# A change to a kernel

A Trainium2 kernel in raw Bass. Each change is traced through the code before it is run; then its result is given, and at the end why.

## The inputs

From the reference program:

~~~python
kernel_name = 'mk_sandwich_d1_jaxref_r4_f5bb2b'
~~~

The reference program's inputs, by name, type and shape:

~~~text
L0_attn_x: float32 [8, 512, 256]
L0_attn_Wqk_t: float32 [256, 256]
L0_attn_Wv_t: float32 [256, 256]
L0_attn_Wo_t: float32 [256, 256]
L0_attn_tau_t: float32 [16, 1, 1]
L0_attn_Wqk_c: float32 [256, 256]
L0_attn_Wv_c: float32 [256, 256]
L0_attn_Wo_c: float32 [256, 256]
L0_attn_tau_c: float32 [8, 1, 1]
L0_attn_ln1_w: float32 [256]
L0_attn_ln1_b: float32 [256]
L0_attn_ln2_w: float32 [256]
L0_attn_ln2_b: float32 [256]
L0_attn_gamma1: float32 [256]
L0_attn_gamma2: float32 [256]
L0_ffn_w_router: float32 [256, 8]
L0_ffn_w1: float32 [8, 256, 1024]
L0_ffn_b1: float32 [8, 1024]
L0_ffn_w2: float32 [8, 1024, 256]
L0_ffn_b2: float32 [8, 256]
~~~

## The kernel

This version passes the check below. Parts that the changes do not touch are left out, as marked.

~~~python
import math
import struct
from contextlib import ExitStack
import numpy as np
import concourse.bass as bass
from concourse import mybir
B, N, D = 8, 512, 256
H, DH = 16, 16
CH, CDH = 8, 32
NE, HID = 8, 1024
EPS = 1e-5
P = 128
C = N // P
KC = D // P
TOK = B * N
SUB = 256
HALVES = SUB // P
SUBTILES = (2 * TOK + NE * (SUB - 1)) // SUB
# ... lines 19 to 24 left out
ROW = D + 4
W1ROW = (D + 1) * HID // P
W2ROW = HID * D // P + D
GROUPS = H // 4
SETS = 2 * GROUPS
UNITS = 4 * SETS
KA = 102
PRE_USES, POST_USES, LATE_USES = 7, 18, 4
# ... lines 33 to 39 stand in the diff
                      ("iota8", 4 * NE), ("region", 4 * NE), ("token", B * C), ("steps", NE * STEPS_E),
                      ("before", VE * VE), ("regions", VE), ("expert_steps", VE), ("unit", SUBTILES),
# ... lines 42 to 46 left out
VEC = {}
_at = 0
for _name, _width in [("gamma1", D), ("gamma2", D), ("tau_t", H), ("tau_c", 2), ("ln1_w", KC), ("ln1_b", KC),
                      ("ln2_w", KC), ("ln2_b", KC), ("router", KC * NE)]:
# ... lines 51 to 61 stand in the diff
    do.update(own)
    def body(b, par, att=True, early=False, pre=False, post=False, late=False, first=False):
        for pos in range(2 * SETS):
            if att:
                do["att"](b, par, pos, first)
# ... lines 67 to 83 left out
    do["drain"](B - 1, 1)
    body(B, 0, att=False, post=True, late=True)
    body(B + 1, 1, att=False, late=True)
def at_least(eng, sem, value):
    if not isinstance(value, int) or value > 0:
        eng.wait_ge(sem, value)
def wait_alone(eng, sem, value, spare):
    eng.wait_ge(sem, value)
    eng.sem_inc(spare, 1)
class Chain:
    def __init__(self, eng, sem, per):
        self.eng, self.sem, self.per, self.n, self.b = eng, sem, per, 0, 0
# ... lines 96 to 98 left out
    def at(self, b):
        assert self.n in (0, self.per), (self.n, self.per)
        self.b, self.n = b, 0
    def wait(self, spare=None):
        self.eng.wait_ge(self.sem, self.b * self.per + self.n)
        if spare is not None:
            self.eng.sem_inc(spare, 1)
def program(nc, x, weights, vecs, consts, experts1, experts2, out):
    f32, bf16, i32, u32 = mybir.dt.float32, mybir.dt.bfloat16, mybir.dt.int32, mybir.dt.uint32
    ACT, ALU, AX = mybir.ActivationFunctionType, mybir.AluOpType, mybir.AxisListType
    ds = bass.ds
    IND = bass.IndirectOffsetOnAxis
    qs = nc.dram_tensor("q_parts", (KC, 3, DH, H // KC, N), bf16, kind="Internal").ap()
    ns = nc.dram_tensor("norm_parts", (3, H, N), bf16, kind="Internal").ap()
    rows = nc.dram_tensor("expert_rows", (NE * TOK, ROW), f32, kind="Internal").ap()
    ys = nc.dram_tensor("choice_rows", (2 * TOK + SUBTILES * SUB, D), f32, kind="Internal").ap()
    outer = ExitStack()
    with outer:
# ... lines 117 to 120 left out
        sb, _, sem = make(outer)
        alone = sem("alone")
        X = sb("X", [P, B * C, D], f32)
        KT = sb("KT", [P, NCONST], f32)
        COUNT = sb("COUNT", [P, C + 1, NE], f32)
# ... lines 126 to 143 left out
        def stats(v, chain, src, st, mv, var, signal):
            v.sem_inc(alone, 1)
            for c in range(C):
                chain.did(v.bn_stats(st[:, c, :], src(c)))
            chain.wait(alone)
            for c in range(C):
                chain.did(v.bn_aggr(mv[:, c, :], st[:, c, :]))
            chain.wait()
            v.tensor_scalar_add(var, mv[:, :, 1], EPS).then_inc(signal, 1)
        STATS = 2 * C
        mix = ExitStack()
        with mix:
# ... lines 156 to 163 left out
            SM = sb("SM", [P, 4, 2, C], f32)
            Z1 = sb("Z1", [P, C, D], f32)
            XT = sb("XT", [P, KC, N], f32)
            QF = sb("QF", [P, KC, N], f32)
            QR = sb("QR", [P, KC, N], f32)
            QP = sb("QP", [P, KC, 3, N], bf16)
# ... lines 170 to 172 left out
            OPA = sb("OPA", [KA, 2, 8 * N], bf16)
            OPB = sb("OPB", [KA, 2, 8 * N], bf16)
            VA = sb("VA", [P, 2, C, H, 32], f32)
            E = sb("E", [P, 2, 4, 2, N], f32)
            OT = sb("OT", [P, GROUPS, N], f32)
            ON = sb("ON", [P, C, D], f32)
            REC = sb("REC", [P, C, H], f32)
            OTN = sb("OTN", [P, KC, N], f32)
            ST2 = sb("ST2", [P, C, 6], f32)
# ... lines 182 to 188 stand in the diff
            LX = sb("LX", [P, 2, CDH], f32)
            LS = sb("LS", [P, 4, 2], f32)
            AT = sb("AT", [P, 2, P], f32)
# ... lines 192 to 194 left out
            ZERO = sb("ZERO", [P, C * ROW], f32)
# ... lines 196 to 202 left out
            PX = sb("PX", [P, 2, C, NE], f32)
# ... lines 204 to 208 left out
            PA = pb("PA", [P, N], f32)
# ... lines 210 to 214 left out
            setup_done, setup_pool, early_links = sem("setup_done"), sem("setup_pool"), sem("early_links")
            pre_links, post_links = sem("pre_links"), sem("post_links")
            z1_ready, rs_ready = sem("z1_ready"), sem("rs_ready")
            qf_ready, sq_ready, qp_ready, np_ready = sem("qf_ready"), sem("sq_ready"), sem("qp_ready"), sem("np_ready")
            pre_full, pre_free = sem("pre_full"), sem("pre_free")
            post_full = sem("post_full")
# ... lines 221 to 227 stand in the diff
                                                              sem("lx_ready"), sem("at_ready"))
            mb_ready, we_ready, z3_ready, z3t_ready = sem("mb_ready"), sem("we_ready"), sem("z3_ready"), sem("z3t_ready")
            lg_ready, pr_ready, oh_ready, slot_ready = sem("lg_ready"), sem("pr_ready"), sem("oh_ready"), sem("slot_ready")
            table_links = sem("table_links")
            rows_clear, x1_ready, x1_links = sem("rows_clear"), sem("x1_ready"), sem("x1_links")
            half_ready = sem("half_ready")
            sent, rows_free = sem("sent"), sem("rows_free")
            HALF = sb("HALF", [P, 2, C], f32)
            WARM = sb("WARM", [P, C], f32)
            var1_ready, root1_ready = sem("var1_ready"), sem("root1_ready")
# ... lines 238 to 257 stand in the diff
                return PA[:, :]
            block = mix.enter_context(nc.Block())
            @block.sync
            def _(sp):
                xv = x.rearrange("(b p c) e -> b p c e", p=P, c=C)
                sp.dma_start(X[:, 0:C, :], xv[0]).then_inc(x_loaded, 16)
                sp.dma_start(VV[:, :], vecs).then_inc(v_loaded, 16)
                sp.dma_start(KT[:, :], consts).then_inc(v_loaded, 16)
                sp.dma_start(W[:, :, :, :], weights.rearrange("p (w k n) -> p w k n", w=6, k=KC)).then_inc(w_loaded, 16)
                for b in range(1, B):
                    sp.dma_start(X[:, C * b:C * b + C, :], xv[b]).then_inc(x_rest, 16)
# ... lines 269 to 297 stand in the diff
                    store_norms(b)
                    load(b, 0)
                do["sq"] = sq
                schedule(sp, do)
            @block.gpsimd
            def _(pool):
                g = nc.gpsimd
                pool.sem_inc(rows_free, 1)
                two_ones = struct.unpack("<f", struct.pack("<I", 0x3F803F80))[0]
# ... lines 307 to 321 stand in the diff
                        pool.wait_ge(qf_ready, KC * b + m + 1)
                        g.tensor_tensor(SQ[:, m, :], QF[:, m, :], QF[:, m, :], ALU.mult).then_inc(sq_ready, 1)
                    return step
                do["qk0"], do["qk1"] = qk(0), qk(1)
                def residual(b, par):
# ... lines 327 to 329 left out
                    g.tensor_copy(mus, MU[:, ds(C * b, C)]).then_inc(x1_links, 1)
                    g.tensor_copy(rss, RS[:, ds(C * b, C)]).then_inc(x1_links, 1)
# ... lines 332 to 338 left out
                def prefix(b, par):
                    pool.wait_ge(rows_clear, 16 * (b + 1))
                    wait_alone(pool, slot_ready, b + 1, alone)
                    for c in range(C):
                        for k in range(2):
                            g.indirect_dma_start(out=rows, out_offset=IND(ap=SLOT[:, k, c:c + 1], axis=0),
                                                 in_=PAY[:, c, :], in_offset=None).then_inc(sent, 16)
                    pool.wait_ge(sent, 16 * 2 * C * (b + 1))
                    pool.sem_inc(rows_free, 1)
# ... lines 348 to 354 stand in the diff
                        rest_of_setup()
                do["norm1"] = norm1
                def root(b, n):
                    pool.wait_ge(var2_ready, 3 * b + n + 1)
                    g.tensor_tensor(SM2[:, 3, :], SM2[:, 0, :], HALF[:, 0, :], ALU.pow).then_inc(root2_ready, 1)
                def proj(b, par):
                    root(b, 0)
# ... lines 362 to 369 stand in the diff
                a = nc.scalar
# ... lines 371 to 374 left out
                def take(b, j):
                    act.wait_ge(pre_full, PRE_USES * b + j + 1)
# ... lines 377 to 381 left out
                def xt(k):
                    def step(b, par):
                        take(b, k)
                        affine(XT[:, k, :], bank(b, k), vec("ln1_w")[:, k:k + 1], vec("ln1_b")[:, k:k + 1]).then_inc(pre_free, 1)
                    return step
                do["xt0"], do["xt1"] = xt(0), xt(1)
                def qk(m):
                    def step(b, par):
                        take(b, 2 + m)
# ... lines 391 to 397 stand in the diff
                do["qk0"], do["qk1"] = qk(0), qk(1)
                def vv(i):
                    def step(b, par):
                        take(b, 5 + i)
                        at_least(act, pv_done, SETS * (b - 1))
                        if isinstance(b, int) and b == 0:
                            act.wait_ge(setup_pool, 6)
                        a.copy(VA[:, par, 2 * i:2 * i + 2, :, 0:DH],
                               PA[:, :].rearrange("p (c h d) -> p c h d", c=2, h=H)).then_inc(pre_free, 1)
                    return step
                do["v0"], do["v1"] = vv(0), vv(1)
                def sq(b, par):
# ... lines 410 to 417 stand in the diff
                        a.copy(OTN[:, m, :], takep(b, 4 + m)).then_inc(post_free[m], 1)
                do["ontok"] = ontok
                def x2t(b, par):
                    for k in range(KC):
                        affine(X2T[:, k, :], takep(b, 8 + k), vec("ln2_w")[:, k:k + 1], vec("ln2_b")[:, k:k + 1]
                               ).then_inc(post_free[k], 1)
                do["x2t"] = x2t
                def qkc(b, par):
# ... lines 426 to 428 left out
                do["qkc"] = qkc
                def mixc(b, par):
                    a.copy(MB[:, :, :], takep(b, 14).rearrange("p (k e) -> p k e", k=2)).then_inc(post_free[0], 1)
                do["mix"] = mixc
                def weff(b, par):
# ... lines 434 to 445 stand in the diff
                    if first and pos == 0:
                        act.wait_ge(setup_done, 1)
                    if pos % 2 == 0:
                        at_least(act, pv_done, SETS * b + s - 1)
# ... lines 450 to 456 left out
                def evacuate(b, g):
                    act.wait_ge(pv_done, SETS * b + 2 * g + 2)
                    if g == 0:
                        at_least(act, post_full, POST_USES * (b - 1) + C)
                    a.copy(OT[:, g, :], PO[:, :]).then_inc(po_read, 1)
# ... lines 462 to 468 left out
                do["drain"] = lambda b, par: evacuate(b, GROUPS - 1)
                def soft_c(b, par):
                    act.wait_ge(l_ready, b + 1)
                    for k in range(2):
                        a.activation(LX[:, k, :], L[:, k, :], ACT.Exp, bias=LS[:, 1, k:k + 1],
# ... lines 474 to 480 stand in the diff
            @block.vector
            def _(dve):
# ... lines 483 to 489 stand in the diff
                    v.tensor_scalar_mul(vec("tau_t"), vec("tau_t"), 2.0 / math.sqrt(DH))
                    v.tensor_scalar_mul(vec("tau_c"), vec("tau_c"), 2.0 / math.sqrt(N))
# ... lines 492 to 496 left out
                    dve.wait_ge(setup_pool, 6)
                early = Chain(dve, early_links, 2 * C + 2)
                pre = Chain(dve, pre_links, 2 * KC + 3)
                post = Chain(dve, post_links, 3 * STATS + 2 * C + 10)
                late = Chain(dve, late_links, 3 * C + 15)
                def take(b, j):
                    dve.wait_ge(pre_full, PRE_USES * b + j + 1)
# ... lines 504 to 506 left out
                def xs(b, c, n=1):
                    return X[:, ds(C * b + c, n), :]
                do = {}
                def norm1(b, par):
                    early.at(b)
                    if isinstance(b, int) and b == 0:
# ... lines 513 to 519 stand in the diff
                    early.wait(alone)
                    for c in range(C):
                        early.did(v.bn_aggr(MV[:, c, :], ST[:, c, :]))
                    early.wait()
                    early.did(v.tensor_scalar_add(var[:, 0, :], MV[:, :, 1], EPS))
# ... lines 525 to 530 stand in the diff
                        i = v.tensor_scalar(Z1[:, c:c + 1, :], xs(b, c), MV[:, c, 0:1], r[:, 1, c:c + 1],
                                            ALU.subtract, ALU.mult)
                    i.then_inc(z1_ready, 1)
# ... lines 534 to 540 stand in the diff
                            pre.at(b)
                        dve.wait_ge(pre_free, PRE_USES * b + 3 + m)
                        pre.did(v.tensor_tensor(QR[:, m, :], QF[:, m, :], QP[:, m, 0, :], ALU.subtract))
                        pre.wait()
                        pre.did(v.tensor_copy(QP[:, m, 1, :], QR[:, m, :]))
# ... lines 546 to 552 stand in the diff
                    dve.wait_ge(pre_free, PRE_USES * b + 5)
                    pre.did(v.tensor_copy(NP[:, 0, :], NF[:, 0, :]))
# ... lines 555 to 561 left out
                def untok(half):
                    def step(b, par):
                        if half == 0:
                            post.at(b)
                        for c in (2 * half, 2 * half + 1):
                            ps = takep(b, c).rearrange("p (h e) -> p h e", e=32)
                            post.did(v.reciprocal(REC[:, c, :], ps[:, :, DH]))
                            post.wait()
                            v.tensor_tensor(ON[:, c, :].rearrange("p (h e) -> p h e", e=DH), ps[:, :, 0:DH],
# ... lines 571 to 581 stand in the diff
                    for i in range(2):
                        v.tensor_tensor(X1[:, 2 * i:2 * i + 2, :], takep(b, 6 + i).rearrange("p (c e) -> p c e", c=2),
# ... lines 584 to 594 stand in the diff
                    v.tensor_tensor(DG[:, :, :], GS[:, :, :], const("ident").unsqueeze(1).to_broadcast([P, 2, P]),
                                    ALU.mult).then_inc(dg_ready, 1)
                do["gram"] = gram
                def dist(b, par):
                    ps = takep(b, 13)[:, 0:2 * P].rearrange("p (k e) -> p k e", k=2)
# ... lines 600 to 606 left out
                    post.wait()
                    for k in range(2):
                        post.did(v.tensor_scalar_mul(L[:, k, :], L[:, k, :], vec("tau_c")[:, k:k + 1]))
                    post.wait()
                    post.did(v.reduce_max(LS[:, 0, :], L[:, :, :], AX.X))
                    post.wait()
                    v.tensor_scalar_mul(LS[:, 1, :], LS[:, 0, :], -1.0).then_inc(l_ready, 1)
                do["dist"] = dist
                def mixc(b, par):
                    dve.wait_ge(lx_ready, 2 * b + 2)
                    post.did(v.reciprocal(LS[:, 3, :], LS[:, 2, :]))
                    post.wait()
                    for k in range(2):
                        post.did(v.tensor_scalar_mul(LX[:, k, :], LX[:, k, :], LS[:, 3, k:k + 1]))
                    post.wait()
# ... lines 622 to 626 left out
                def chan(b, par):
                    for i in range(2):
                        v.tensor_tensor(X1[:, 2 * i:2 * i + 2, :], takep(b, 16 + i).rearrange("p (c e) -> p c e", c=2),
# ... lines 630 to 653 stand in the diff
                    dve.wait_ge(late_free, LATE_USES * b + 3)
# ... lines 655 to 661 stand in the diff
                    late.did(v.reciprocal(R4[:, 2, :], R4[:, 1, :]))
                    late.wait()
                    late.did(v.tensor_tensor(PR[:, :, :], PR[:, :, :], bc(R4[:, 2, :]), ALU.mult))
                    late.wait(alone)
                    for c in range(C):
                        late.did(v.max(TOP[:, c, :], PR[:, c, :]))
                    late.wait(alone)
                    for c in range(C):
                        late.did(v.max_index(TI[:, c, :], TOP[:, c, :], PR[:, c, :]))
                    late.wait()
                    late.did(v.tensor_copy(TF[:, :, 0:2], TI[:, :, 0:2]))
                    late.wait()
                    iota = const("iota8").rearrange("p (c e) -> p c e", e=NE)
                    for k in range(2):
                        late.did(v.tensor_tensor(OH[:, k, :, :], iota, bc(TF[:, :, k]), ALU.is_equal))
                    late.did(v.tensor_copy(PAY[:, :, D:D + 2], TOP[:, :, 0:2]))
# ... lines 678 to 687 stand in the diff
                        late.did(v.tensor_tensor(COUNT[:, c + 1, :], COUNT[:, c, :], PX[:, 1, c, :], ALU.add))
                        late.wait()
                    late.did(v.tensor_tensor(RK[:, 0, :, :], COUNT[:, 0:C, :], PX[:, 0, :, :], ALU.add))
                    late.wait()
                    late.did(v.tensor_copy(COUNT[:, 0, :], COUNT[:, C, :]))
# ... lines 693 to 706 left out
            def _(pe):
# ... lines 708 to 710 left out
                def give(b, j):
                    if isinstance(b, int) and b == 0 and j < 4:
# ... lines 713 to 729 stand in the diff
                do = {}
                def pv(b, par, s, jc):
                    g, jp = s // 2, s % 2
                    if jc == 0:
                        pe.wait_ge(e_ready, UNITS * b + 4 * s + 4)
                        if s == 0:
                            pe.wait_ge(pre_free, PRE_USES * (b + 1))
# ... lines 737 to 741 left out
                    if jc == 1:
                        i.then_inc(pv_done, 1)
# ... lines 744 to 751 stand in the diff
                        at_least(pe, e_ready, UNITS * b + u - 1)
                        hh = (4 * (s // 2) + h) % 8
                        for jc in range(2):
                            key = hh * N + (2 * (s % 2) + jc) * P
                            ins = t.matmul(PS[:, u % 2, jc, :], OPA[0:KA, m, key:key + P], OPB[0:KA, m, hh * N:hh * N + N],
# ... lines 757 to 769 left out
                def xt(k):
                    def step(b, par):
                        pe.wait_ge(z1_ready, b + 1)
                        ps = give(b, k)
# ... lines 774 to 778 left out
                def qk(m):
                    def step(b, par):
                        ps = give(b, 2 + m)
                        if isinstance(b, int) and b == 0:
                            pe.wait_ge(w_loaded, 16)
                        for k in range(KC):
                            i = t.matmul(ps[:, :], W[:, wqk, k, m * P:m * P + P], XT[:, k, :], start=(k == 0), stop=(k == KC - 1))
                        i.then_inc(pre_full, 1)
                    return step
                do["qk0"], do["qk1"] = qk(0), qk(1)
                def sq(b, par):
                    ps = give(b, 4)
                    for m in range(KC):
                        pe.wait_ge(sq_ready, KC * b + m + 1)
# ... lines 793 to 795 left out
                def vv(i):
                    def step(b, par):
                        ps = give(b, 5 + i)
# ... lines 799 to 806 left out
                def untok(half):
                    def step(b, par):
                        pe.wait_ge(po_read, GROUPS * (b + 1))
                        for c in (2 * half, 2 * half + 1):
                            ps = givep(b, c)
# ... lines 812 to 816 left out
                def ontok(b, par):
                    emptied(pe, b, 2)
                    emptied(pe, b, 3)
                    for m in range(KC):
                        ps = givep(b, 4 + m)
# ... lines 822 to 825 left out
                def rows_times(b, j, lhs, rhs):
                    for i in range(2):
                        ps = givep(b, j + i)
# ... lines 829 to 834 left out
                def proj(b, par):
# ... lines 836 to 841 left out
                def x2t(b, par):
                    pe.wait_ge(z2_ready, b + 1)
                    for k in range(KC):
                        ps = givep(b, 8 + k)
# ... lines 846 to 849 left out
                def qkc(b, par):
# ... lines 851 to 854 left out
                def gram(b, par):
                    emptied(pe, b, 10)
                    emptied(pe, b, 11)
                    ps = givep(b, 12)
# ... lines 859 to 864 left out
                def dist(b, par):
                    pe.wait_ge(dg_ready, b + 1)
                    ps = givep(b, 13)
# ... lines 868 to 872 left out
                def mixc(b, par):
                    pe.wait_ge(at_ready, b + 1)
                    ps = givep(b, 14)
# ... lines 876 to 879 left out
                def weff(b, par):
                    emptied(pe, b, 14)
                    ps = givep(b, 15)
# ... lines 883 to 888 left out
                def chan(b, par):
# ... lines 890 to 892 left out
                def z3t(b, par):
                    pe.wait_ge(z3_ready, b + 1)
                    for k in range(KC):
                        ps = give_late(b, k)
# ... lines 897 to 900 left out
                def logits(b, par):
                    pe.wait_ge(late_free, LATE_USES * b + KC)
                    ps = give_late(b, 2)
# ... lines 904 to 909 left out
                def prefix(b, par):
                    pe.wait_ge(oh_ready, b + 1)
                    ps = give_late(b, 3)
                    sel = OH[:, 2, :, :].rearrange("p c e -> p (c e)")
                    t.matmul(ps[:, 0:C * NE], const("lower"), sel, start=True, stop=True)
                    t.matmul(ps[:, C * NE:2 * C * NE], const("ones"), sel, start=True, stop=True).then_inc(late_full, 1)
# ... lines 916 to 929 left out
def fill_tables(nc, dve, table_links, COUNT, const, free, tables):
    v, ALU, AX = nc.vector, mybir.AluOpType, mybir.AxisListType
    RI, WI, OK, DUMP, FE = tables
    S, at = SUBTILES, [0]
# ... lines 934 to 989 left out
    first, limit, expert, row = chosen[:, 0, :], chosen[:, 1, :], chosen[:, 2, :], take(S, HALVES)
# ... lines 991 to 1005 left out
def stage2(nc, make, tables, const, alone, rows, ys, experts1, experts2):
# ... lines 1007 to 1015 left out
    WIDE = 2 * SUB
# ... lines 1017 to 1019 left out
    with ctx:
        sb, pb, sem = make(ctx)
# ... lines 1022 to 1061 left out
        def _(sp):
            for t in range(NUNITS):
                row = nc.sync.value_load(WI[0:1, t:t + 1], min_val=0, max_val=(NE - 1) * P)
                if t >= 2:
                    sp.wait_ge(b1_ready, t - 1)
                    sp.wait_ge(w1_lo, PIECES * (t - 1))
                sp.dma_start(WG1[:, t % 2, :], experts1[bass.ds(row, P), :]).then_inc(w1_loaded[t % 2], 16)
                if t >= 2:
                    sp.wait_ge(b2_ready, t - 1)
                    sp.wait_ge(w2_lo, PIECES * (t - 1))
                sp.dma_start(WG2[:, t % 2, :], experts2[bass.ds(row, P), :]).then_inc(w2_loaded[t % 2], 16)
        @block.gpsimd
        def _(pool):
# ... lines 1075 to 1089 left out
            def weigh_bias(t):
# ... lines 1091 to 1093 left out
                g.tensor_tensor(BW[:, 0:n, :], WG2[:, t % 2, HC * D:].unsqueeze(1).to_broadcast([P, n, D]),
                                G[:, t % 2, 0:n].unsqueeze(2).to_broadcast([P, n, D]), ALU.mult).then_inc(b2_ready, 1)
# ... lines 1096 to 1107 left out
        def _(act):
            a = nc.scalar
            def prepare(t):
# ... lines 1111 to 1113 left out
                a.copy(XP[:, 0, :, 0:width(t)], PT[:, :, 0:width(t)]).then_inc(x_hi, 1)
                act.wait_ge(w1_loaded[t % 2], 16 * (t // 2 + 1))
                a.copy(B1[:, :], WG1[:, t % 2, KC * HID:]).then_inc(b1_ready, 1)
                for q in PIECE_ORDER:
                    a.copy(piece(W1P[:, 0, :], q), piece(WG1[:, t % 2, :], q)).then_inc(w1_hi, 1)
                act.wait_ge(w2_loaded[t % 2], 16 * (t // 2 + 1))
                for q in range(PIECES):
                    if t >= 1:
                        act.wait_ge(y_region, chunk_free(t - 1, 2 * q + 1))
                    a.copy(piece(W2P[:, 0, :], q), piece(WG2[:, t % 2, :], q)).then_inc(w2_hi, 1)
            def hidden(t):
                n = chunks_per_group(t)
                act.wait_ge(b1_ready, t + 1)
                for j in range(groups_of(t)):
# ... lines 1128 to 1136 left out
                    a.copy(region(0, j), PH[:, u % BANKS, :]).then_inc(h_hi, 1)
# ... lines 1138 to 1202 left out
        def _(pe):
            m = nc.tensor
            terms = ((0, 0), (0, 1), (1, 0))
            def first(t):
                n, w = chunks_per_group(t), width(t)
                pe.wait_ge(x_lo, t + 1)
                for j in range(groups_of(t)):
# ... lines 1210 to 1216 left out
                    for c in range(n * j, n * j + n):
                        at = c % n * w
# ... lines 1219 to 1232 left out
            def second(t):
# ... lines 1234 to 1236 left out
                for c in range(HC):
# ... lines 1238 to 1242 left out
                    for i in range(blocks_of(t)):
                        for a, o in terms:
                            at = j * WIDE + c % n * w + i * P
# ... lines 1246 to 1256 left out
def stage3(nc, make, X, rsqrt, ys, out):
# ... lines 1258 to 1260 left out
    CC = 2 * C
    ctx = ExitStack()
    with ctx:
        sb, pb, sem = make(ctx)
        YC = sb("YC", [P, 2, 2, 2, C * D], f32)
        S = sb("S", [P, 2, CC, D], f32)
# ... lines 1267 to 1270 left out
        SM = sb("SMF", [P, 3, CC], f32)
        R = sb("RF3", [P, 2, 2, CC], f32)
# ... lines 1273 to 1280 left out
        def _(sp):
            for i in range(STEPS3):
                at_least(sp, summed, 2 * (i - 1))
                for h in range(2):
                    sp.dma_start(YC[:, i % 2, h, :, :], yv[2 * i + h]).then_inc(loaded[i % 2][h], 16)
# ... lines 1286 to 1294 left out
        def _(dve):
# ... lines 1296 to 1298 left out
            def add(i):
                at_least(dve, stored[i % 2], 32 * (i // 2))
                for h in range(2):
                    dve.wait_ge(normed, CC * i + C * h + C)
                    b = 2 * i + h
                    v.tensor_tensor(O[:, i % 2, C * h:C * h + C, :], T[:, i % 2, C * h:C * h + C, :],
                                    X[:, C * b:C * b + C, :], ALU.add).then_inc(added, 1)
# ... lines 1306 to 1346 left out
        at, w = CONST[name]
# ... lines 1348 to 1385 left out
        at, w = VEC[name]
# ... lines 1387 to 1403 left out
~~~

## The check

Each version is built for the chip and then run in the instruction-level simulator with its race detector on. The run must end, and the outputs must be finite and agree with the reference within bounds. A version can fail by a data race, a semaphore race, a deadlock, NaN or inf, wrong values, a read of memory that it has not written, or a refusal by the build. The simulator fills memory that was never written with NaN and refuses most reads of bytes that still belong to an earlier tile.

## Change 1, to the kernel above

~~~diff
--- before.py
+++ after.py
@@ -33,7 +33,7 @@
 BEHIND = 3
 BANK = POST_USES // 2
 LOADS = 16 * 11
-STORES = 16 * (H + 1)
+STORES = 16 * (3 * KC + 1)
 CONST = {}
 _at = 0
 for _name, _width in [("ident", P), ("lower", P), ("ones", P), ("neg_half", P), ("indicator", 2 * H),
@@ -51,11 +51,11 @@
     VEC[_name] = (_at, _width)
     _at += _width
 NVEC = _at
-EARLY_AT = {9: ['norm1']}
-PRE_AT = {0: ['xt0'], 1: ['xt1'], 2: ['qk0'], 3: ['qk1'], 7: ['sq'], 14: ['v0'], 15: ['v1']}
-POST_AT = {2: ['residual'], 3: ['untok0'], 4: ['untok1', 'ontok'], 5: ['proj'], 8: ['x2t'], 9: ['qkc'], 10: ['gram', 'clear'],
+EARLY_AT = {8: ['norm1'], 9: ['z1']}
+PRE_AT = {0: ['xt0'], 1: ['xt1'], 2: ['qk0'], 3: ['qk1', 'split0'], 4: ['split1'], 7: ['sq'], 14: ['v0'], 15: ['v1']}
+POST_AT = {2: ['residual', 'untok0'], 3: ['untok1'], 4: ['ontok'], 5: ['proj'], 6: ['z2'], 8: ['x2t'], 9: ['qkc'], 10: ['gram'],
            11: ['dist'], 12: ['soft_c'], 13: ['mix'], 14: ['weff'], 15: ['chan']}
-LATE_AT = {8: ['z3t'], 9: ['logits'], 10: ['soft'], 13: ['prefix']}
+LATE_AT = {0: ['chan_add'], 1: ['chan_norm'], 4: ['z3t'], 5: ['logits'], 6: ['soft'], 8: ['top'], 11: ['prefix'], 12: ['begin']}
 STEPS = [name for at in (EARLY_AT, PRE_AT, POST_AT, LATE_AT) for names in at.values() for name in names]
 def schedule(eng, own):
     do = dict.fromkeys(STEPS + ["att", "att_end", "drain"], lambda *_: None)
@@ -182,7 +182,8 @@
             MV2 = sb("MV2", [P, C, 2], f32)
             SM2 = sb("SM2", [P, 6, C], f32)
             X1 = sb("X1", [P, C, D], f32)
-            Z2, X2T, QC, Z3T = ON, OTN, ON, QF
+            Z3T = sb("Z3T", [P, KC, N], f32)
+            Z2, X2T, QC = ON, OTN, ON
             GS = sb("GS", [P, 2, P], f32)
             DG = sb("DG", [P, 2, P], f32)
             L = sb("L", [P, 2, CDH], f32)
@@ -221,7 +222,7 @@
             late_full, late_free, late_links = sem("late_full"), sem("late_free"), sem("late_links")
             post_free = [sem("post_free0"), sem("post_free1")]
             q_written = sem("q_written")
-            op_loaded = [sem("op_loaded0"), sem("op_loaded1")]
+            op_loaded = [sem(f"op_loaded{g}") for g in range(GROUPS)]
             s_full, e_ready, pv_done, po_read = sem("s_full"), sem("e_ready"), sem("pv_done"), sem("po_read")
             on_ready, otn_ready, z2_ready, x2t_ready = sem("on_ready"), sem("otn_ready"), sem("z2_ready"), sem("x2t_ready")
             qc_ready, dg_ready, l_ready, lx_ready, at_ready = (sem("qc_ready"), sem("dg_ready"), sem("l_ready"),
@@ -238,20 +239,27 @@
             var2_ready, root2_ready = sem("var2_ready"), sem("root2_ready")
             def emptied(eng, b, j):
                 eng.wait_ge(post_free[j % 2], BANK * b + j // 2 + 2)
-            def operand(tile, m):
-                return tile[:, m, :].rearrange("p (h n) -> p h n", h=H // KC)
-            def load_keys(eng, m):
-                a, v = operand(OPA, m), qs[m].rearrange("k d h n -> (k d) h n")
+            def operand(tile, g):
+                first = g % 2 * 4
+                return tile[:, g // 2, :].rearrange("p (h n) -> p h n", h=H // KC)[:, first:first + 4]
+            def load_keys(eng, g):
+                a, first = operand(OPA, g), g % 2 * 4
+                v = qs[g // 2].rearrange("k d h n -> (k d) h n")[:, first:first + 4]
                 for at, parts in ((0, 3), (3, 2), (5, 1)):
-                    eng.dma_start(a[DH * at:DH * (at + parts)], v[0:DH * parts]).then_inc(op_loaded[m], 16)
-                eng.dma_start(a[6 * DH:6 * DH + 3], ns[:, 8 * m:8 * m + 8, :]).then_inc(op_loaded[m], 16)
-            def load_queries(eng, m):
-                o = operand(OPB, m)
+                    eng.dma_start(a[DH * at:DH * (at + parts)], v[0:DH * parts]).then_inc(op_loaded[g], 16)
+                eng.dma_start(a[6 * DH:6 * DH + 3], ns[:, 4 * g:4 * g + 4, :]).then_inc(op_loaded[g], 16)
+            def load_queries(eng, g):
+                o, first = operand(OPB, g), g % 2 * 4
                 for at, part in ((5, 2), (4, 1), (3, 1), (2, 0), (1, 0), (0, 0)):
-                    eng.dma_start(o[DH * at:DH * at + DH], qs[m][part]).then_inc(op_loaded[m], 16)
-                eng.dma_start(o[6 * DH + 3:6 * DH + 6], ns[:, 8 * m:8 * m + 8, :]).then_inc(op_loaded[m], 16)
-            def late_over(b):
-                return LATE_USES * (b + 1)
+                    eng.dma_start(o[DH * at:DH * at + DH], qs[g // 2][part][:, first:first + 4]).then_inc(op_loaded[g], 16)
+                eng.dma_start(o[6 * DH + 3:6 * DH + 6], ns[:, 4 * g:4 * g + 4, :]).then_inc(op_loaded[g], 16)
+            def late_bank():
+                return PA[:, :]
+            def others_emptied(pe, b, j):
+                if isinstance(b, int) and b + BEHIND >= B:
+                    pe.wait_ge(pre_free, PRE_USES * B)
+                else:
+                    pe.wait_ge(pre_free, PRE_USES * (b + BEHIND) + (4 if j == 0 else 5))
             def bank(b, j):
                 if isinstance(b, int) and b == 0 and j in (1, 2):
                     return PB[:, j - 1, :]
@@ -269,29 +277,30 @@
                 sp.wait_ge(setup_pool, 6)
                 def store(b, m):
                     wait_alone(sp, qp_ready, KC * b + m + 1, alone)
-                    at_least(sp, op_loaded[m], LOADS * b)
-                    for h in range(H // KC):
-                        sp.dma_start(qs[m][:, :, h, :].rearrange("x d n -> d x n"), QP[DH * h:DH * h + DH, m, :, :]
-                                     ).then_inc(q_written, 16)
+                    for g in (2 * m, 2 * m + 1):
+                        at_least(sp, op_loaded[g], LOADS * b)
+                    for k in range(3):
+                        sp.dma_start(qs[m][k].rearrange("d h n -> h d n"), QP[:, m, k, :]).then_inc(q_written, 16)
                 def store_norms(b):
                     at_least(sp, np_ready, b + 1)
                     sp.dma_start(ns.rearrange("x h n -> h x n"), NP[:, :, :]).then_inc(q_written, 16)
                 def load(b, m):
                     wait_alone(sp, q_written, STORES * (b + 1), alone)
                     at_least(sp, s_full, UNITS * b - UNITS // 2 * (1 - m))
-                    load_keys(sp, m)
-                    if not (isinstance(b, int) and b == 0):
-                        load_queries(sp, m)
+                    for g in (2 * m, 2 * m + 1):
+                        load_keys(sp, g)
+                        if not (isinstance(b, int) and b == 0 and g == 0):
+                            load_queries(sp, g)
+                def clear(b):
+                    sp.dma_start(rows.rearrange("(e b p r) f -> b p e (r f)", e=NE, b=B, p=P)[ds(b, 1)]
+                                 .rearrange("a p e f -> (a p) e f"),
+                                 ZERO[:, :].unsqueeze(1).to_broadcast([P, NE, C * ROW])).then_inc(rows_clear, 16)
                 def att(b, par, pos, first):
                     if pos == 0:
                         load(b, 1)
+                    if pos == 9:
+                        clear(b)
                 do = {"att": att}
-                def clear(b, par):
-                    at_least(sp, rows_free, b + 1)
-                    sp.dma_start(rows.rearrange("(e b p r) f -> b p e (r f)", e=NE, b=B, p=P)[ds(b, 1)]
-                                 .rearrange("a p e f -> (a p) e f"),
-                                 ZERO[:, :].unsqueeze(1).to_broadcast([P, NE, C * ROW])).then_inc(rows_clear, 16)
-                do["clear"] = clear
                 def sq(b, par):
                     store(b, 0)
                     store(b, 1)
@@ -307,15 +316,16 @@
                 g.memset(HALF[:, :, :], -0.5).then_inc(half_ready, 1)
                 pool.wait_ge(half_ready, 1)
                 g.memset(OPA[6 * DH:KA, :, :].bitcast(f32), two_ones).then_inc(setup_pool, 1)
+                pool.wait_ge(setup_pool, 1)
+                g.memset(AT[:, :, :], 0.0).then_inc(setup_pool, 1)
+                g.memset(ZERO[:, :], 0.0).then_inc(setup_pool, 1)
+                g.memset(COUNT[:, :, :], 0.0).then_inc(setup_pool, 1)
                 def rest_of_setup():
                     pool.wait_ge(z1_ready, 1)
-                    pool.wait_ge(setup_pool, 1)
+                    pool.wait_ge(setup_pool, 4)
                     g.memset(OPB[6 * DH:KA, :, :].bitcast(f32), two_ones).then_inc(setup_pool, 1)
-                    pool.wait_ge(setup_pool, 2)
+                    pool.wait_ge(setup_pool, 5)
                     g.memset(VA[:, :, :, :, :], 1.0).then_inc(setup_pool, 1)
-                    g.memset(AT[:, :, :], 0.0).then_inc(setup_pool, 1)
-                    g.memset(ZERO[:, :], 0.0).then_inc(setup_pool, 1)
-                    g.memset(COUNT[:, :, :], 0.0).then_inc(setup_pool, 1)
                 do = {}
                 def qk(m):
                     def step(b, par):
@@ -348,7 +358,7 @@
                 do["prefix"] = prefix
                 def norm1(b, par):
                     if isinstance(b, int) and b == 0:
-                        pool.wait_ge(setup_pool, 1)
+                        pool.wait_ge(setup_pool, 4)
                     pool.wait_ge(var1_ready, b + 1)
                     g.tensor_tensor(SM[:, 3, :, :], SM[:, 0, :, :], HALF[:, 0:2, :], ALU.pow).then_inc(root1_ready, 1)
                     if isinstance(b, int) and b == 0:
@@ -362,8 +372,10 @@
                 do["proj"] = proj
                 def chan(b, par):
                     root(b, 1)
+                do["chan"] = chan
+                def chan_add(b, par):
                     root(b, 2)
-                do["chan"] = chan
+                do["chan_add"] = chan_add
                 schedule(pool, do)
             @block.scalar
             def _(act):
@@ -391,7 +403,6 @@
                         at_least(act, sq_ready, KC * b)
                         at_least(act, qp_ready, KC * b)
                         at_least(act, q_written, STORES * b)
-                        at_least(act, lg_ready, b - BEHIND + 1)
                         a.copy(QF[:, m, :], bank(b, 2 + m)).then_inc(qf_ready, 1)
                         a.copy(QP[:, m, 0, :], bank(b, 2 + m)).then_inc(pre_free, 1)
                     return step
@@ -410,8 +421,7 @@
                     if isinstance(b, int) and b == 0:
                         act.wait_ge(q_written, STORES)
                         act.wait_ge(setup_pool, 6)
-                        for m in range(KC):
-                            load_queries(act, m)
+                        load_queries(act, 0)
                 do["sq"] = sq
                 def ontok(b, par):
                     for m in range(KC):
@@ -434,12 +444,9 @@
                     a.copy(WE[:, :, :], takep(b, 15).rearrange("p (k e) -> p k e", k=2)).then_inc(post_free[1], 1)
                 do["weff"] = weff
                 def z3t(b, par):
-                    if not isinstance(b, int) or b + BEHIND < B:
-                        act.wait_ge(sq_ready, KC * (b + BEHIND + 1))
-                        act.wait_ge(qp_ready, KC * (b + BEHIND + 1))
                     for k in range(KC):
                         act.wait_ge(late_full, LATE_USES * b + k + 1)
-                        a.copy(Z3T[:, k, :], PA[:, :]).then_inc(late_free, 1)
+                        a.copy(Z3T[:, k, :], late_bank()).then_inc(late_free, 1)
                 do["z3t"] = z3t
                 def att(b, par, pos, first):
                     s = pos // 2
@@ -474,7 +481,7 @@
                                      accum_out=LS[:, 2, k:k + 1]).then_inc(lx_ready, 1)
                 do["soft_c"] = soft_c
                 def soft(b, par):
-                    act.wait_ge(lg_ready, b + 2)
+                    act.wait_ge(lg_ready, b + 1)
                     a.activation(PR[:, :, :], LG[:, :, :], ACT.Exp).then_inc(pr_ready, 1)
                 do["soft"] = soft
                 schedule(act, do)
@@ -483,7 +490,6 @@
                 v = nc.vector
                 for bank in range(2):
                     dve.sem_inc(post_free[bank], 1)
-                dve.sem_inc(lg_ready, 1)
                 def scales():
                     dve.wait_ge(v_loaded, 32)
                     dve.wait_ge(w_loaded, 16)
@@ -513,7 +519,7 @@
                         dve.wait_ge(x_loaded, 16)
                     if isinstance(b, int) and b == 1:
                         dve.wait_ge(x_rest, 16 * (B - 1))
-                    var, r = SM[:, 0, :, :], SM[:, 3, :, :]
+                    var = SM[:, 0, :, :]
                     dve.sem_inc(alone, 1)
                     for c in range(C):
                         early.did(v.bn_stats(ST[:, c, :], X[:, ds(C * b + c, 1), :].rearrange("p a e -> p (a e)")))
@@ -525,6 +531,9 @@
                     v.tensor_scalar(var[:, 1, :], MV[:, :, 1], 1.0 + EPS, EPS * EPS, ALU.mult, ALU.add).then_inc(var1_ready, 1)
                     early.did(v.tensor_copy(MU[:, ds(C * b, C)], MV[:, :, 0]))
                     early.wait()
+                do["norm1"] = norm1
+                def z1(b, par):
+                    r = SM[:, 3, :, :]
                     dve.wait_ge(root1_ready, b + 1)
                     at_least(dve, pre_full, PRE_USES * (b - 1) + 2)
                     for c in range(C):
@@ -534,7 +543,7 @@
                     v.tensor_copy(RS[:, ds(C * b, C)], r[:, 0, :]).then_inc(rs_ready, 1)
                     if isinstance(b, int) and b == 0:
                         scales()
-                do["norm1"] = norm1
+                do["z1"] = z1
                 def qk(m):
                     def step(b, par):
                         if m == 0:
@@ -546,7 +555,7 @@
                         pre.wait()
                         v.tensor_tensor(QP[:, m, 2, :], QR[:, m, :], QP[:, m, 1, :], ALU.subtract).then_inc(qp_ready, 1)
                     return step
-                do["qk0"], do["qk1"] = qk(0), qk(1)
+                do["split0"], do["split1"] = qk(0), qk(1)
                 def sq(b, par):
                     take(b, 4)
                     v.tensor_copy(NF[:, 0, :], PA[0:H, :]).then_inc(pre_free, 1)
@@ -571,11 +580,11 @@
                                             REC[:, c, :].unsqueeze(2).to_broadcast([P, H, DH]), ALU.mult).then_inc(post_free[c % 2], 1)
                     return step
                 do["untok0"], do["untok1"] = untok(0), untok(1)
-                def stats2(b, n, src):
-                    var, r = SM2[:, 0, :], SM2[:, 3, :]
-                    stats(v, post, src, ST2, MV2, var, var2_ready)
+                def stats2(b, src):
+                    stats(v, post, src, ST2, MV2, SM2[:, 0, :], var2_ready)
+                def root2(b, n):
                     dve.wait_ge(root2_ready, 3 * b + n + 1)
-                    return MV2, r
+                    return MV2, SM2[:, 3, :]
                 def proj(b, par):
                     dve.wait_ge(x1_ready, 2 * (b + 1))
                     dve.sem_inc(alone, 1)
@@ -584,11 +593,14 @@
                                         X1[:, 2 * i:2 * i + 2, :], ALU.add).then_inc(post_free[i], 1)
                     emptied(dve, b, 6)
                     emptied(dve, b, 7)
-                    mv, r = stats2(b, 0, lambda c: X1[:, c, :])
+                    stats2(b, lambda c: X1[:, c, :])
+                do["proj"] = proj
+                def z2(b, par):
+                    mv, r = root2(b, 0)
                     for c in range(C):
                         i = v.tensor_scalar(Z2[:, c, :], X1[:, c, :], mv[:, c, 0:1], r[:, c:c + 1], ALU.subtract, ALU.mult)
                     i.then_inc(z2_ready, 1)
-                do["proj"] = proj
+                do["z2"] = z2
                 def gram(b, par):
                     v.tensor_copy(GS[:, :, :], takep(b, 12)[:, 0:2 * P].rearrange("p (k e) -> p k e", k=2)).then_inc(post_free[0], 1)
                     emptied(dve, b, 12)
@@ -630,24 +642,30 @@
                                         X1[:, 2 * i:2 * i + 2, :], ALU.add).then_inc(post_free[i], 1)
                     emptied(dve, b, 16)
                     emptied(dve, b, 17)
-                    mv, r = stats2(b, 1, lambda c: X1[:, c, :])
+                    stats2(b, lambda c: X1[:, c, :])
+                do["chan"] = chan
+                def chan_add(b, par):
+                    mv, r = root2(b, 1)
                     for c in range(C):
                         post.did(v.tensor_scalar(X1[:, c, :], X1[:, c, :], mv[:, c, 0:1], r[:, c:c + 1], ALU.subtract, ALU.mult))
                     post.wait()
                     post.did(v.tensor_tensor(xs(b, 0, C), xs(b, 0, C), X1[:, :, :], ALU.add))
                     post.wait()
-                    mv, r = stats2(b, 2, lambda c: X[:, ds(C * b + c, 1), :].rearrange("p a e -> p (a e)"))
+                    stats2(b, lambda c: X[:, ds(C * b + c, 1), :].rearrange("p a e -> p (a e)"))
+                do["chan_add"] = chan_add
+                def chan_norm(b, par):
+                    mv, r = root2(b, 2)
                     dve.wait_ge(rows_free, b + 1)
                     for c in range(C):
                         i = v.tensor_scalar(PAY[:, c:c + 1, 0:D], xs(b, c), mv[:, c, 0:1], r[:, c:c + 1], ALU.subtract, ALU.mult)
                     i.then_inc(z3_ready, 1)
-                do["chan"] = chan
+                do["chan_norm"] = chan_norm
                 def bc(ap):
                     return ap.unsqueeze(2).to_broadcast([P, C, NE])
                 def logits(b, par):
                     late.at(b)
                     dve.wait_ge(late_full, LATE_USES * b + 3)
-                    ps = PA[:, 0:C * NE].rearrange("p (c e) -> p c e", e=NE)
+                    ps = late_bank()[:, 0:C * NE].rearrange("p (c e) -> p c e", e=NE)
                     late.did(v.reduce_max(R4[:, 0, :], ps, AX.X))
                     late.wait()
                     v.tensor_tensor(LG[:, :, :], ps, bc(R4[:, 0, :]), ALU.subtract).then_inc(late_free, 1)
@@ -655,7 +673,7 @@
                     v.tensor_copy(PAY[:, :, D + 3], const("token").rearrange("p (b c) -> p b c", c=C)[:, ds(b, 1), :]
                                   .rearrange("p a c -> p (a c)")).then_inc(lg_ready, 1)
                 do["logits"] = logits
-                def soft(b, par):
+                def top(b, par):
                     dve.wait_ge(pr_ready, b + 1)
                     late.did(v.reduce_sum(R4[:, 1, :], PR[:, :, :], AX.X))
                     late.wait()
@@ -678,10 +696,10 @@
                     late.did(v.tensor_copy(PAY[:, :, D + 2], TF[:, :, 0]))
                     late.wait()
                     v.tensor_tensor(OH[:, 2, :, :], OH[:, 0, :, :], OH[:, 1, :, :], ALU.add).then_inc(oh_ready, 1)
-                do["soft"] = soft
+                do["top"] = top
                 def prefix(b, par):
                     dve.wait_ge(late_full, LATE_USES * b + 4)
-                    v.tensor_copy(PX[:, :, :, :], PA[:, 0:2 * C * NE].rearrange("p (k c e) -> p k c e", k=2, c=C)
+                    v.tensor_copy(PX[:, :, :, :], late_bank()[:, 0:2 * C * NE].rearrange("p (k c e) -> p k c e", k=2, c=C)
                                   ).then_inc(late_free, 1)
                     dve.wait_ge(late_free, LATE_USES * b + 4)
                     for c in range(C):
@@ -713,17 +731,16 @@
                         at_least(pe, pre_free, KC if j >= KC else 0)
                     else:
                         at_least(pe, pre_free, PRE_USES * b + j)
+                    if j == 4:
+                        at_least(pe, late_free, LATE_USES * (b - BEHIND) + 3)
                     if j == 5:
-                        at_least(pe, late_free, late_over(b - BEHIND))
+                        at_least(pe, late_free, LATE_USES * (b - BEHIND) + 4)
                     return bank(b, j)
                 def give_late(b, j):
-                    if j == 0:
-                        if isinstance(b, int) and b + BEHIND >= B:
-                            pe.wait_ge(pre_free, PRE_USES * B)
-                        else:
-                            pe.wait_ge(pre_free, PRE_USES * (b + BEHIND) + 5)
+                    if j in (0, 3):
+                        others_emptied(pe, b, j)
                     at_least(pe, late_free, LATE_USES * b + j)
-                    return PA
+                    return late_bank()
                 def givep(b, j):
                     pe.wait_ge(post_free[j % 2], BANK * b + j // 2 + 1)
                     return PB[:, j % 2, :]
@@ -744,8 +761,8 @@
                 def att(b, par, pos, first):
                     s = pos // 2
                     m = s // (SETS // 2)
-                    if pos % SETS == 0:
-                        pe.wait_ge(op_loaded[m], LOADS * (b + 1))
+                    if pos % GROUPS == 0:
+                        pe.wait_ge(op_loaded[pos // GROUPS], LOADS * (b + 1))
                     for i in range(2):
                         h = 2 * (pos % 2) + i
                         u = 4 * s + h
~~~

### Trace

1. The diff, in its order.
 - `STORES` goes from 16·17 = 272 to 16·(3·2+1) = 112.
 - The schedule tables move steps and split norm1/z1, qk/split, proj/z2, chan/chan_add/chan_norm and soft/top. `clear` leaves `POST_AT`.
 - `Z3T` gets its own tile of KC·N·4 = 4096 bytes per partition.
 - `op_loaded` becomes four semaphores, and operands load per group of four heads.
 - `late_bank` and `others_emptied` are new helpers over bank PA and `pre_free`.
 - `store` issues three DMAs per m. `clear(b)` runs in `att` at pos 9 without its `rows_free` wait.
 - Pool memsets are reordered, and `root(b, 2)` moves to `chan_add`.
 - Act loses its `lg_ready` guards and loads only group 0.
 - DVE steps are split, and the `lg_ready` pre-increment goes.
 - PE takes new PA gates and waits per group.

2. Store counts. Each m issues 3 DMAs, so two m give 6, and `store_norms` gives 1: 7·16 = 112. `QP[:, m, k, :]` has 128 partitions of 512 values. `qs[m][k]` is (16, 8, 512), viewed `"d h n -> h d n"`, so partition 16h+d goes to head h, d. The old slice `QP[DH * h:DH * h + DH, ...]` placed data the same way. The DRAM side may carry the blocking. This closes.

3. Load counts. `load_keys` issues 3+1 DMAs and `load_queries` 6+1, which is 11 per group, and `LOADS` is 176. For b=0, group 0, sp issues 4 and act issues 7, both on `op_loaded[0]`, total 176. For g=1, sp issues all 11. PE waits at pos 0, 4, 8 and 12 on groups 0 to 3. Pos 4 gives s=2, whose head group is s//2 = 1, and m = 0 still holds. Act and sp write disjoint tiles OPB and OPA there. This closes.

4. Do the memsets still precede use? `setup_pool` counts two_ones(1), then AT, ZERO, COUNT (2..4), then OPB (5) and VA (6). Sp waits for 6 before its stores and before any `clear` reads ZERO. The total is still 6.

5. PA between pre and late. Late(b) sits two bodies after attention(b), in the body that runs pre(b+3). Pre uses 0..3 end at pos 3, z3t starts at pos 4 after `pre_free` 7(b+3)+4. Pre use 4 at pos 7 waits `late_free` 4b+3, satisfied by logits at pos 5. Prefix at pos 11 waits 7(b+3)+5, and v0 at pos 14 waits 4b+4. Alternation is complete and no cycle shows. For b=5, `PRE_USES * B` = 56 is the final count. This closes.

6. Removal of `lg_ready` guards. They protected QF while Z3T aliased it, and Z3T now has its own bytes. `logits` gives one increment per batch, and soft waits b+1. Act rewrites Z3T only after `late_full` of the next batch, which PE issues after its earlier logits matmuls in program order, and MATMULs complete in that order by "TensorE: Matmul & The Clock Gate" of the Trainium skill. This closes.

7. PAY and SM2. `chan_norm` keeps `dve.wait_ge(rows_free, b + 1)`, so PAY is not rewritten while scatters read it. Pool's root calls run n=0 at proj, n=1 at chan and n=2 at chan_add, matching `3 * b + n + 1`. The waits in residual that protect X1 are left out.

8. Does `clear` without `rows_free` touch bytes that a scatter writes? Clear(b) writes, per expert, ranks 512b to 512b+511. Scatter of an earlier batch b' reaches at most rank 512(b'+1)−1, below 512b. The bytes are disjoint, so overlap is not the fault.

9. The semaphore of `clear` is another matter. Before, clear(b) ran after `at_least(sp, rows_free, b + 1)`. That value needs prefix(b−1), which starts with `pool.wait_ge(rows_clear, 16 * (b + 1))` for its own batch, 16b. So one clear at most was outstanding when a wait for it was pending. Now sp issues clear(0) in body 0, clear(1) in body 1 and clear(2) in body 2 at pos 9. Prefix(0) comes in body 2 at pos 11 and waits for 16.

10. What orders clear(1) after clear(0)? Between them sp waits on `qp_ready`, `op_loaded`, `np_ready`, `q_written` and `s_full`. None is on `rows_clear` itself, whose only printed wait is pool's. Three DMAs, 48 increments, may have been issued by the time of the wait for 16. The Trainium skill, "DMA: Bandwidth & Descriptors", says that two DMAs in flight sharing one semaphore let a wait pass early, and that the same queue does not order completions. So, if nothing orders the clears, 16 can be composed of increments from clear(0), clear(1) and clear(2) while part of block 0 is still unwritten. In body 5, prefix(3) waits for 64 while clear(4) and clear(5) may already be issued. The last, prefix(7), waits for 128, the full total, and is sound. Elsewhere `q_written` and `op_loaded` wait for a closed total before the next DMAs, so this is the only new partial wait on DMA increments.

11. The DVE chain. `chan_add` uses `post.wait()` without `post.at(b)`, and now runs in the body after `chan`. `wait` uses `self.b * self.per + self.n`. Code such as `isinstance(b, int)` points to a runtime loop. At the first traced loop body `self.b` is what the earlier trace left, so on a later trip the chain waits could be too low, leaving `xs` and X1 links unordered. The loop lines are left out, so this stays a possible second fault. If the prologue value is right on the first trip, it would appear later than prefix(0).

12. Weighing. Store totals, load totals, PA gates and the Z3T move close. If nothing orders the clears, the `rows_clear` wait can be met by increments of different clears from the first prefix on, whatever the loop form. The chain's stale batch number would be a data race on a later trip and rests on unseen lines. The forecast is that the first report is a semaphore race on `rows_clear`.

Verdict before the run: it fails with a semaphore race (chance of passing: 20 in 100).

### Result

The version failed with a data race.

~~~text
RaceCondition: Single-core race (core 0)
READ(X1) without proper synchronization with prior op WRITE(X1) which is DVE instruction #411, but this READ is only synchronized with DVE instructions through #410.
Prior Instruction I-2238 : DVE TensorScalarPtr wait:S[root2_ready]>=R[DVE_tmp_2235] out=[dt.float32@X1_set:[[1024, 128], [1, 256]]] in=[dt.float32@X1_set:[[1024, 128], [1, 256]], dt.float32@MV2_set:[[8, 128], [1, 1]], dt.float32@SM2_set+12:[[24, 128], [1, 1]]] op0=AluOpType.subtract reverse0=False op1=AluOpType.mult reverse1=False apply_transpose=False is_tensor_scalar_addr=False is_scalar_tensor_tensor=False is_tensor_tensor_scan=False negate_second_output=False  update:S[post_links]++1
Current Instruction I-2243 : DVE TensorTensor out=[dt.float32@X_set:R[DVE_tmp_2250][[8192, 128], [1, 1024]]] in=[dt.float32@X_set:R[DVE_tmp_2250][[8192, 128], [1, 1024]], dt.float32@X1_set:[[1024, 128], [1, 1024]]] op=AluOpType.add  update:S[post_links]++1
~~~

## Trying a fix

Step 11 found it: I-2243 reads `X1` after I-2238's write because `post.wait()` in `chan_add` keeps an earlier trace's `post.b`. DVE #410 is likely covered through `root2_ready`; #411 needs the current batch, with `n` kept. Step 10's doubt about `rows_clear` is met too, by ordering successive clears.

~~~diff
--- before.py
+++ after.py
@@ -293,4 +293,5 @@
                             load_queries(sp, g)
                 def clear(b):
+                    at_least(sp, rows_clear, 16 * b)
                     sp.dma_start(rows.rearrange("(e b p r) f -> b p e (r f)", e=NE, b=B, p=P)[ds(b, 1)]
                                  .rearrange("a p e f -> (a p) e f"),
@@ -646,4 +647,5 @@
                 do["chan"] = chan
                 def chan_add(b, par):
+                    post.b = b
                     mv, r = root2(b, 1)
                     for c in range(C):
~~~

Every chain wait in `chan_add`, those inside `stats2` included, now counts from its own batch; `post.at` still sees a full count at the next `untok0`. Each clear follows completion of the previous one, which needs nothing later, so no cycle arises. No count or space total changes. The remaining risk lies in left-out waits, above all whether `residual` waits for the moved `X1` reads, and in how the loop passes `b`. Chance of passing: 80 in 100.

The patched version passed the check.

The pass confirms that the chain waits in `chan_add` now cover their links; the patched version was not run on a chip. `post.b = b` cures the fault. The wait in `clear` answers step 10's doubt, which no message confirmed. It rules out any overlap of successive clears. The fear about `residual`, a guess at left-out lines, did not come true in the check.

## Why change 1 failed

The rule comes from the code: `Chain.wait` waits for `self.b * self.per + self.n`, and after `__init__` the only printed setter of `self.b` is `at(b)`. Before the change `chan_add` was part of `chan`, in the body whose `untok0` had called `post.at(b)`. That protected it.

With C = 4, `per` is 3·8 + 8 + 10 = 42. The step owns 4 + 1 + 8 = 13 links, so its first wait should be for 42b + 33. The VectorE page of the Trainium skill says that the DRAIN does not make a same-engine read-after-write safe, so on a chip program order on the engine does not stand in for this wait. No run here shows which elements, if any, a chip would read stale.

The trace in hindsight. Step 11 found the fault but left it as "a possible second fault", and step 12 ranked it behind `rows_clear`. The printed `at(b)` and `wait`, with `chan_add` at pos 0 and `untok0` at pos 2, already showed a chain read before it is re-based. Counting 29 + 4 links on top of 42b would have made it the leading risk.

The forecast of a semaphore race as the first report was wrong. The doubt of steps 9 and 10 is a separate matter. It would hold only if an increment of a later clear was ordered neither after pool's wait nor after the increments which that wait counted. The old wait on `rows_free` kept a later clear behind the earlier prefix. The patched version orders the clears, so its pass does not show whether the check would have reported them.

Step 7 matched the `root2_ready` counts but did not follow `post` through the same move.

To carry over. When a step moves across a loop-body boundary, check every Python-side counter its waits read: which call last set it at trace time, and whether that value is right on later trips of a runtime loop.
